# A change to a kernel

A Trainium2 kernel in raw Bass. Each change is traced through the code before it is run; then its result is given, and at the end why.

## The inputs

From the reference program:

~~~python
kernel_name = 'mk_audio_tower_d1_tok_audfeat256_r4_e6fe4e'
~~~

The reference program's inputs, by name, type and shape:

~~~text
x: float32 [8, 4, 256]
L0_tok_W1: float32 [64, 4]
L0_tok_b1: float32 [64]
L0_tok_W2: float32 [64, 64]
L0_tok_b2: float32 [64]
L0_tok_W3: float32 [64, 4]
L0_tok_b3: float32 [64]
L0_tok_W4: float32 [64, 64]
L0_tok_b4: float32 [64]
L0_attn_Wq: float32 [64, 64]
L0_attn_Wk: float32 [64, 64]
L0_attn_Wv: float32 [64, 64]
L0_attn_w_mlp: float32 [32]
L0_attn_b_mlp: float32 [1]
L0_ffn_Wg: float32 [64, 8]
L0_ffn_bg: float32 [8]
L0_ffn_W1: float32 [8, 64, 256]
L0_ffn_b1: float32 [8, 256]
L0_ffn_W2: float32 [8, 256, 64]
L0_ffn_b2: float32 [8, 64]
~~~

## The kernel

This version passes the check below. Parts that the changes do not touch are left out, as marked.

~~~python
from contextlib import ExitStack
from concourse import mybir
ALU = mybir.AluOpType
ACT = mybir.ActivationFunctionType
F32 = mybir.dt.float32
BF16 = mybir.dt.bfloat16
U32 = mybir.dt.uint32
B, DIN, L = 8, 4, 256
D, E, H = 64, 8, 256
G, DG = 2, 32
T = 8
EPS = 1e-5
P = 128
PAIRS = B // 2
TOK = 2 * L
TT = TOK // P
BLOCKS = 4
SLOTS = 32
# ... lines 19 to 100 stand in the diff
        self.blocks = range(2 * halves[0], 2 * halves[-1] + 2)
# ... lines 102 to 112 left out
def build(nc, xw, sel_d, tokw, ident_d, fold_d, iota_d, wa_d, wf_d, wd_d, b1_d, b2_d, bg_d, bm_d,
          wsc_d, gates_dram, out_d):
    with ExitStack() as ctx:
        def sb(name, shape, dt=F32):
            return ctx.enter_context(nc.sbuf_tensor(name, shape, dt))
        def sem(name):
            return ctx.enter_context(nc.semaphore(name))
        x_sb = sb("x_sb", [32 * GROUPS, 3, L])
        x_pc = sb("x_pc", [32 * GROUPS, 3, 3, L], BF16)
# ... lines 122 to 128 stand in the diff
        wa_sb = sb("wa_sb", [P, 3, P])
# ... lines 130 to 137 left out
        ones32 = sb("ones32", [P, 32])
        neg_half = sb("neg_half", [P, TT])
        euler = sb("euler", [P, TT])
        zeros = sb("zeros", [P, TOK], BF16)
# ... lines 142 to 157 stand in the diff
        nmx = sb("nmx", [P, 2 * BLOCKS])
# ... lines 159 to 178 left out
        o_sb = sb("o_sb", [P, TT, D])
# ... lines 180 to 198 stand in the diff
        def tiles(ap, u):
# ... lines 200 to 215 left out
            return ap.rearrange("p (b t) -> p b t", b=2)
# ... lines 217 to 223 stand in the diff
        rstd1_ready = sem("rstd1_ready"); rstd2_ready = sem("rstd2_ready")
        nbm_ready = sem("nbm_ready")
        xs_mm = sem("xs_mm"); xs_ready = sem("xs_ready")
        tok_mm = [[sem(f"tok_mm{i}{b}") for b in range(2)] for i in range(2)]
        tok_relu = [[sem(f"tok_relu{i}{b}") for b in range(2)] for i in range(2)]
        h1_mm = sem("h1_mm"); h1_ready = sem("h1_ready"); h1_stats = sem("h1_stats")
        xn1_ready = sem("xn1_ready"); xa_mm = sem("xa_mm"); xa_ready = sem("xa_ready")
        qk_mm = sem("qk_mm"); keys_mm = sem("keys_mm"); v_mm = sem("v_mm")
        qk_ready = sem("qk_ready"); v_ready = sem("v_ready")
        relu_dve = sem("relu_dve"); relu_act = sem("relu_act"); score_mm = sem("score_mm")
        score_kept = sem("score_kept"); nmx_ready = sem("nmx_ready"); exp_ready = sem("exp_ready")
        pt_mm = sem("pt_mm"); pt_ready = sem("pt_ready"); pv_mm = sem("pv_mm")
        att_ready = sem("att_ready"); att_t = sem("att_t"); h2_ready = sem("h2_ready")
# ... lines 237 to 244 left out
        dve_step = sem("dve_step"); pool_step = sem("pool_step")
# ... lines 246 to 341 left out
        def _(act):
            def stack_inputs(p):
                for b in range(2):
                    act.wait_ge(xs_mm, 2 * p + (b + 1 if p == 0 else 2))
# ... lines 346 to 379 stand in the diff
                        act.wait_ge(keys_mm, p + 1)
                for m in range(8 - ACT_TILES[p][g], 8):
# ... lines 382 to 388 stand in the diff
                    act.wait_ge(nmx_ready, k + 1)
                for qi in range(2):
# ... lines 391 to 393 left out
            def gelu(k, i):
# ... lines 395 to 402 left out
                nc.scalar.activation(hid[:, n % 8, 0:t], up_psum(k, i), ACT.Gelu,
                                     bias=b1[:, col:col + 1]).then_inc(gelu_ready, 1)
            def keep_wt(k):
# ... lines 406 to 408 left out
                if k == len(UNITS) - 1:
                    for half, src in enumerate((u.misc, u.xf_bank)):
                        nc.scalar.copy(wbc[:, u.pair % 2, 2 * half:2 * half + 2, u.gate_cols],
                                       bank[src][:].rearrange("p (e t) -> p e t", e=2)).then_inc(wbc_copied, 1)
# ... lines 413 to 415 left out
                nc.scalar.copy(wt_sb[:, 0:t], bank[u.misc][0:E, 0:t]).then_inc(wt_ready, 1)
# ... lines 417 to 423 stand in the diff
                        exps(k, u.blocks[i])
                    for i in due(n, u.pair, u.at, "act_gelu"):
# ... lines 426 to 428 left out
                for p in range(PAIRS):
# ... lines 430 to 437 stand in the diff
                        keep_qk(p)
                if 0 <= n < SLOTS * PAIRS:
                    if n % SLOTS == 0:
                        act.wait_ge(qk_ready, 2 * (n // SLOTS + 1))
                    relu_tiles(n)
        @block.vector
        def _(dve):
# ... lines 445 to 461 stand in the diff
                link(ins)
                for i in u.tiles:
                    ins = vec.bn_aggr(mv[:, k, i, :], stats[:, k, i, :])
                link(ins)
                return vec.tensor_scalar(tiles(rstd[:, k], u), tiles(mv[:, k], u)[:, :, 1], EPS, None, ALU.add)
            def stats1(p):
# ... lines 468 to 493 stand in the diff
                if n >= RING:
                    dve.wait_ge(score_mm, n - RING + 1)
# ... lines 496 to 503 stand in the diff
                if p >= 1:
# ... lines 505 to 530 left out
            def weigh(k):
                u = UNITS[k]
                n = P * len(u.halves)
                dve.wait_ge(pv_mm, k + 1)
# ... lines 535 to 539 left out
            def residual1(k):
                u = UNITS[k]
                dve.wait_ge(att_t, k + 1)
                if u.pair >= 2:
# ... lines 544 to 550 stand in the diff
                dve.wait_ge(h2_ready, k + 1)
                if u.pair >= 1:
                    dve.wait_ge(xn2_ready, u.pair)
                token_stats(h2[:, u.pair % 2], 1, u).then_inc(h2_stats, 1)
# ... lines 555 to 608 left out
            def weigh_expert(k, ep):
# ... lines 610 to 619 left out
                vec.scalar_tensor_tensor(product(k, ep), bank[DOWNB][:, 0:u.tok],
                                         b2[:, ep:ep + 1], wbc[:, u.pair % 2, ep, u.gate_cols],
                                         ALU.add, ALU.mult).then_inc(prod_ready, 1)
            def residual2(k):
# ... lines 624 to 631 left out
                    return
# ... lines 633 to 638 stand in the diff
            link(vec.tensor_tensor(x_sb[:, 0], x_sb[:, 0], x_pc[:, 0, 0], ALU.subtract))
            link(vec.tensor_copy(x_pc[:, 1, 0], x_sb[:, 0]))
# ... lines 641 to 644 left out
            dve.wait_ge(consts_set, 1)
            for n in range(FIRST, LAST):
# ... lines 647 to 649 left out
                for k, u in enumerate(UNITS):
# ... lines 651 to 668 left out
                    for _ in due(n, u.pair, u.at, "dve_out"):
# ... lines 670 to 677 stand in the diff
                        norm1(p)
                    for _ in due(n, p, TOKEN_AT[p], "dve_xa"):
# ... lines 680 to 682 left out
                if 0 <= n < SLOTS * PAIRS:
                    if n % SLOTS == 0:
                        dve.wait_ge(qk_ready, 2 * (n // SLOTS + 1))
                    relu_tiles(n)
        @block.tensor
        def _(pe):
            mm = nc.tensor.matmul
            def keep_warm(n):
                for _ in range(n):
                    mm(bank[DOWNB][:], zeros[:, 0:P], zeros[:], start=True, stop=True)
            def stack_inputs(p):
                if p == 0:
                    pe.wait_ge(xpc0_ready, 1)
                else:
# ... lines 697 to 703 stand in the diff
                    c = 1 + 2 * p + b
                    rows = slice(32 * (c % 3), 32 * (c % 3) + KR)
                    for i in range(3):
                        ins = mm(stack_psum(p, b), sel[rows, i, :], x_pc[rows, i, c // 3, :],
                                 start=(i == 0), stop=(i == 2))
# ... lines 709 to 752 stand in the diff
                if p == 0:
# ... lines 754 to 759 left out
            def project(p):
                if p == 0:
# ... lines 762 to 775 stand in the diff
                if p == 0:
# ... lines 777 to 783 stand in the diff
                if s == 0 and 4 * p + blk >= 2:
                    pe.wait_ge(score_kept, 4 * p + blk - 1)
                pe.wait_ge(relu_dve, n + 1)
# ... lines 787 to 792 left out
            def transpose_probs(k, blk):
                u = UNITS[k]
                pe.wait_ge(exp_ready, 4 * u.pair + blk + 1)
# ... lines 796 to 802 stand in the diff
                    pe.wait_ge(v_ready, PAIRS)
                    pe.wait_ge(qk_ready, 2 * PAIRS)
# ... lines 805 to 812 left out
            def attend(k):
# ... lines 814 to 816 left out
                pe.wait_ge(v_ready, u.pair + 1)
# ... lines 818 to 824 stand in the diff
                ins.then_inc(pv_mm, 1)
# ... lines 826 to 832 left out
            def transpose_xn2(k):
# ... lines 834 to 839 stand in the diff
                    pe.wait_ge(relu_act, SLOTS * PAIRS)
# ... lines 841 to 846 left out
            def gate(k):
# ... lines 848 to 855 stand in the diff
                    ins = mm(bank[u.misc][:, E * i:E * (i + 1)], xf[:, u.pair % 2, P * t:P * (t + 1)],
                             wf_sb[:, E * H // 2:], start=True, stop=True)
                ins.then_inc(gate_mm, 1)
            def transpose_gates(k):
                u = UNITS[k]
                pe.wait_ge(w_ready, k + 1)
                if k == len(UNITS) - 1:
                    for ep in range(E // 2):
                        dst = bank[(u.misc, u.xf_bank)[ep // 2]]
# ... lines 865 to 905 left out
            def fold_experts(k, ep):
# ... lines 907 to 919 left out
                for i in range(len(u.tiles)):
                    lhs = product(k, ep) if last_unit else acc
# ... lines 922 to 925 left out
# ... lines 926 to 932 stand in the diff
                for k, u in enumerate(UNITS):
                    for i in due(n, u.pair, u.at, "pe_probs"):
# ... lines 935 to 968 left out
def kernel(x, L0_tok_W1, L0_tok_b1, L0_tok_W2, L0_tok_b2, L0_tok_W3, L0_tok_b3, L0_tok_W4, L0_tok_b4,
# ... lines 970 to 974 left out
    f = lambda a: np.asarray(a)
# ... lines 976 to 1013 stand in the diff
    arrays["iota"] = np.tile(np.arange(E, dtype=np.float32), (P, 1))
    wv = f(L0_attn_Wv).reshape(DG, G, D).transpose(1, 0, 2).reshape(D, D)
    wa = np.zeros((P, 3, P), np.float32)
    for at in (0, 64):
# ... lines 1018 to 1046 left out
~~~

## The check

Each version is built for the chip and then run in the instruction-level simulator with its race detector on. The run must end, and the outputs must be finite and agree with the reference within bounds. A version can fail by a data race, a semaphore race, a deadlock, NaN or inf, wrong values, a read of memory that it has not written, or a refusal by the build. The simulator fills memory that was never written with NaN and refuses most reads of bytes that still belong to an earlier tile. The race detector takes semaphore waits and drains, with what follows from them, as order. Queue order serves between TensorE's matmuls and transposes, except in the row-tile case below; on another engine it does not order a compute instruction's write after an earlier compute instruction's read, whatever the distance. It also counts as data races, when nothing orders them, two engines on one PSUM bank and 32-partition quadrant, reads included; two matmuls from different row tiles of one tiling mode into one bank and quadrant; and two Pool instructions in which different Q7 cores both read or both write the same 16 partitions, the cores being counted from each operand's start partition. A wait on an engine's compute instruction covers its earlier compute instructions. Most reads of SBUF or PSUM bytes last written under another tensor's name are refused, padding included.

## Change 1, to the kernel above

~~~diff
--- before.py
+++ after.py
@@ -19,82 +19,83 @@
 KEYS_FROM = 3
 RING = 6
 LAG = 3
-KR = 11
-KX = 3 * 3 * 8 + 3 * 3
-WX = 256
+KR = 7
+KP = 3 * 3 * 4 + 3 * 3
+KX = 64 + KP
+WX = 128
 GROUPS = 3
 HT = H // P
 EULER = 2.718281828459045
 TOKEN_AT = [
     dict(
-        pe_stack=(-31,), pe_step=(-30, -29, -20, -20, -20, -13, -13, -11), pe_out=(-10,), pe_xa=(-6,),
-        pe_project=(-3,), act_stack=(-32,), act_step=(-28, -25, -22, -15, -15, -15, -15, -12),
-        act_out=(-8,), act_qk=(0,), dve_step=(-26, -26, -23, -22, -21, -19, -18, -16), dve_stats=(-9,),
-        dve_xa=(-2,), dve_v=(0,), pool_norm=(-5,), pe_values=(-3,), pe_keys=(1,), dve_norm=(-7,)),
+        pe_stack=(-26,), pe_step=(-21, -21, -21, -16, -16, -14, -12, -9), pe_out=(-8,), pe_xa=(-3,),
+        pe_project=(-2,), act_stack=(-27,), act_step=(-25, -24, -22, -20, -19, -18, -7, -5), act_out=(-3,),
+        act_qk=(0,), dve_step=(-16, -16, -16, -16, -14, -13, -12, -9), dve_stats=(-6,), dve_xa=(-2,),
+        dve_v=(-1,), pool_norm=(-10,), pe_values=(-2,), pe_keys=(3,), dve_norm=(-4,)),
     dict(
-        pe_stack=(-59,), pe_step=(-50, -43, -40, -39, -39, -39, -39, -38), pe_out=(-31,), pe_xa=(-20,),
-        pe_project=(-10,), act_stack=(-56,), act_step=(-45, -41, -38, -38, -37, -37, -36, -36),
-        act_out=(-30,), act_qk=(-10,), dve_step=(-49, -46, -46, -40, -40, -39, -35, -33), dve_stats=(-27,),
-        dve_xa=(-10,), dve_v=(-8,), pool_norm=(-36,), pool_inputs=(-43,), pe_values=(-9,), pe_keys=(2,),
+        pe_stack=(-49,), pe_step=(-47, -43, -41, -38, -38, -37, -36, -35), pe_out=(-31,), pe_xa=(-22,),
+        pe_project=(-16,), act_stack=(-52,), act_step=(-42, -39, -36, -35, -35, -35, -35, -34),
+        act_out=(-31,), act_qk=(-14,), dve_step=(-45, -42, -41, -41, -37, -37, -35, -34), dve_stats=(-29,),
+        dve_xa=(-20,), dve_v=(-14,), pool_norm=(-20,), pool_inputs=(-55,), pe_values=(-16,), pe_keys=(3,),
         dve_norm=(-25,)),
     dict(
-        pe_stack=(-61,), pe_step=(-60, -58, -57, -53, -52, -51, -50, -47), pe_out=(-43,), pe_xa=(-39,),
-        pe_project=(-36,), act_stack=(-63,), act_step=(-60, -58, -56, -53, -51, -50, -49, -46),
-        act_out=(-43,), act_qk=(-34,), dve_step=(-61, -58, -55, -54, -52, -50, -47, -45), dve_stats=(-41,),
-        dve_xa=(-37,), dve_v=(-29,), pool_norm=(-39,), pe_values=(-36,), pe_keys=(1,), dve_norm=(-39,)),
+        pe_stack=(-62,), pe_step=(-61, -58, -55, -54, -53, -50, -48, -45), pe_out=(-43,), pe_xa=(-35,),
+        pe_project=(-29,), act_stack=(-61,), act_step=(-60, -58, -55, -53, -51, -50, -46, -43),
+        act_out=(-41,), act_qk=(-19,), dve_step=(-60, -58, -56, -55, -52, -51, -48, -46), dve_stats=(-41,),
+        dve_xa=(-32,), dve_v=(-18,), pool_norm=(-49,), pe_values=(-22,), pe_keys=(0,), dve_norm=(-38,)),
     dict(
-        pe_stack=(-62,), pe_step=(-61, -59, -55, -53, -49, -45, -43, -42), act_stack=(-61,),
-        act_step=(-61, -57, -53, -50, -49, -46, -46, -39),
-        dve_step=(-60, -55, -55, -54, -48, -44, -43, -37), pe_out=(-38,), act_out=(-33,), dve_stats=(-29,),
-        pool_norm=(-41,), pe_xa=(-28,), dve_xa=(-26,), pe_project=(-27,), act_qk=(-24,), pe_values=(-12,),
-        dve_v=(-2,), pe_keys=(-1,), dve_norm=(-28,))]
-FREED = {2: 1, 3: 3}
+        pe_stack=(-77,), pe_step=(-72, -68, -67, -63, -62, -60, -56, -55), act_stack=(-75,),
+        act_step=(-71, -67, -65, -63, -60, -59, -57, -55),
+        dve_step=(-71, -69, -67, -64, -63, -59, -57, -54), pe_out=(-54,), act_out=(-52,), dve_stats=(-52,),
+        pool_norm=(-69,), pe_xa=(-50,), dve_xa=(-50,), pe_project=(-48,), act_qk=(-44,), pe_values=(-46,),
+        dve_v=(-45,), pe_keys=(2,), dve_norm=(-51,))]
+FREED = {2: 1, 3: 2}
 WARM_UP, WARM_STACK, WARM_STEP = 17, 3, 1
-KEEP_AT = [(14, 24, 34, 34), (15, 23, 29, 36), (16, 22, 35, 35), (14, 17, 29, 34)]
+KEEP_AT = [(15, 24, 33, 33), (13, 23, 34, 36), (16, 26, 35, 35), (14, 17, 33, 36)]
 ACT_TILES = [
-    (6, 1, 1, 1, 1, 7, 2, 7, 2, 2, 7, 2, 7, 5, 3, 5, 5, 1, 2, 7, 6, 1, 1, 7, 5, 1, 6, 3, 3, 2, 3, 4),
-    (2, 4, 3, 6, 1, 2, 5, 5, 2, 2, 3, 7, 5, 6, 7, 4, 5, 6, 2, 1, 1, 7, 2, 5, 1, 4, 1, 1, 2, 6, 1, 7),
-    (2, 6, 1, 7, 1, 1, 3, 5, 4, 4, 1, 4, 1, 6, 7, 7, 6, 4, 3, 7, 4, 3, 2, 1, 1, 1, 4, 4, 5, 4, 2, 1),
-    (2, 1, 7, 6, 5, 1, 4, 1, 2, 1, 2, 7, 7, 7, 7, 5, 6, 2, 2, 1, 2, 4, 6, 4, 1, 5, 2, 3, 3, 6, 2, 6)]
+    (3, 1, 1, 7, 4, 5, 5, 3, 2, 2, 1, 6, 4, 5, 5, 3, 1, 2, 5, 1, 5, 5, 1, 7, 1, 6, 5, 3, 2, 6, 1, 7),
+    (2, 4, 3, 1, 6, 2, 6, 5, 6, 4, 2, 6, 7, 6, 7, 2, 1, 4, 6, 4, 4, 5, 1, 2, 4, 3, 3, 2, 5, 1, 2, 6),
+    (1, 3, 3, 7, 1, 2, 4, 4, 1, 7, 1, 4, 6, 2, 5, 7, 7, 3, 7, 2, 6, 1, 1, 2, 1, 6, 2, 4, 2, 3, 4, 2),
+    (1, 1, 7, 5, 1, 4, 1, 7, 4, 5, 1, 4, 5, 7, 5, 6, 5, 1, 3, 1, 1, 4, 1, 6, 5, 1, 6, 1, 2, 3, 4, 7)]
 UNIT_AT = [
     dict(
-        pe_probs=(37, 39, 40, 41), pe_attend=(42,), pe_att_t=(45,), pe_xf=(51,), pe_gate=(53,),
-        pe_gates_t=(58,), pe_up=(54, 56, 58, 60, 65, 66, 67, 68), pe_down=(62, 66, 67, 72), pe_fold=(80,),
-        act_exp=(37, 37, 37, 37),
-        act_gelu=(55, 55, 56, 56, 58, 58, 62, 63, 65, 65, 67, 67, 69, 69, 70, 71), act_wt=(59,),
-        dve_neg=(35,), dve_pt=(38, 39, 40, 41), dve_weigh=(43,), dve_resid=(46,), dve_xf=(50,),
-        dve_top=(55,), dve_gates=(55,), dve_prod=(65, 67, 70, 77), dve_out=(80,), pool_norm=(34,),
-        pool_exp=(45,), pool_sum=(47, 47, 60, 69), dve_norm=(48,)),
+        pe_probs=(38, 39, 41, 42), pe_attend=(42,), pe_att_t=(44,), pe_xf=(50,), pe_gate=(53,),
+        pe_gates_t=(57,), pe_up=(53, 56, 57, 60, 63, 66, 67, 68), pe_down=(62, 66, 67, 76), pe_fold=(80,),
+        act_exp=(38, 38, 38, 38),
+        act_gelu=(54, 54, 56, 56, 57, 58, 62, 62, 65, 65, 67, 67, 69, 69, 72, 72), act_wt=(57,),
+        dve_neg=(34,), dve_pt=(37, 38, 41, 42), dve_weigh=(43,), dve_resid=(46,), dve_xf=(50,),
+        dve_top=(53,), dve_gates=(55,), dve_prod=(65, 67, 70, 78), dve_out=(80,), pool_norm=(28,),
+        pool_exp=(32,), pool_sum=(66, 69, 76, 78), dve_norm=(47,)),
     dict(
-        pe_probs=(37, 37, 39, 40), pe_attend=(43,), pe_att_t=(47,), pe_xf=(51,), pe_gate=(52,),
-        pe_gates_t=(55,), pe_up=(52, 55, 56, 57, 59, 63, 64, 67), pe_down=(56, 63, 67, 68), pe_fold=(77,),
-        act_exp=(37, 37, 37, 37),
-        act_gelu=(52, 52, 53, 53, 55, 57, 59, 59, 60, 61, 62, 66, 67, 67, 68, 68), act_wt=(54,),
-        dve_neg=(36,), dve_pt=(38, 39, 42, 43), dve_weigh=(45,), dve_resid=(47,), dve_xf=(50,),
-        dve_top=(51,), dve_gates=(53,), dve_prod=(62, 66, 69, 75), dve_out=(78,), pool_norm=(45,),
-        pool_exp=(47,), pool_sum=(65, 69, 70, 74), dve_norm=(48,)),
+        pe_probs=(36, 38, 39, 43), pe_attend=(44,), pe_att_t=(47,), pe_xf=(51,), pe_gate=(52,),
+        pe_gates_t=(55,), pe_up=(52, 55, 56, 57, 60, 64, 66, 67), pe_down=(56, 65, 68, 70), pe_fold=(79,),
+        act_exp=(37, 38, 39, 39),
+        act_gelu=(52, 52, 53, 53, 56, 57, 58, 59, 62, 62, 66, 66, 67, 67, 68, 68), act_wt=(54,),
+        dve_neg=(36,), dve_pt=(38, 39, 42, 44), dve_weigh=(46,), dve_resid=(47,), dve_xf=(50,),
+        dve_top=(52,), dve_gates=(53,), dve_prod=(63, 66, 69, 76), dve_out=(78,), pool_norm=(49,),
+        pool_exp=(51,), pool_sum=(64, 71, 73, 73), dve_norm=(48,)),
     dict(
-        pe_probs=(37, 39, 41, 41), pe_attend=(43,), pe_att_t=(45,), pe_xf=(51,), pe_gate=(52,),
-        pe_gates_t=(53,), pe_up=(52, 53, 54, 56, 60, 62, 63, 64), pe_down=(54, 62, 63, 68), pe_fold=(71,),
-        act_exp=(36, 36, 39, 43),
-        act_gelu=(52, 52, 53, 53, 55, 55, 59, 59, 61, 61, 62, 63, 65, 65, 65, 67), act_wt=(53,),
-        dve_neg=(36,), dve_pt=(39, 40, 41, 42), dve_weigh=(43,), dve_resid=(45,), dve_xf=(49,),
-        dve_top=(50,), dve_gates=(50,), dve_prod=(59, 60, 65, 69), dve_out=(71,), pool_norm=(49,),
-        pool_exp=(57,), pool_sum=(59, 62, 62, 68), dve_norm=(48,)),
+        pe_probs=(37, 38, 40, 41), pe_attend=(42,), pe_att_t=(46,), pe_xf=(51,), pe_gate=(52,),
+        pe_gates_t=(53,), pe_up=(52, 53, 54, 57, 60, 62, 63, 65), pe_down=(54, 62, 63, 69), pe_fold=(71,),
+        act_exp=(36, 36, 37, 39),
+        act_gelu=(53, 53, 54, 54, 55, 56, 58, 59, 61, 61, 61, 61, 64, 64, 64, 64), act_wt=(54,),
+        dve_neg=(35,), dve_pt=(37, 40, 41, 42), dve_weigh=(44,), dve_resid=(45,), dve_xf=(49,),
+        dve_top=(50,), dve_gates=(50,), dve_prod=(59, 61, 67, 70), dve_out=(79,), pool_norm=(41,),
+        pool_exp=(46,), pool_sum=(56, 56, 59, 67), dve_norm=(48,)),
     dict(
-        pe_probs=(20, 22), pe_attend=(25,), pe_att_t=(28,), pe_xf=(32,), pe_gate=(33,), pe_gates_t=(36,),
-        pe_up=(33, 35, 36, 39, 40, 42, 43, 46), pe_down=(38, 42, 44, 48), pe_fold=(56,), act_exp=(19, 19),
-        act_gelu=(35, 35, 35, 36, 44, 44, 44, 45, 45, 45, 45, 45, 45, 45, 45, 45), act_wt=(39,),
-        dve_neg=(17,), dve_pt=(20, 24), dve_weigh=(26,), dve_resid=(27,), dve_xf=(31,), dve_top=(32,),
-        dve_gates=(36,), dve_prod=(40, 41, 51, 55), dve_out=(69,), pool_norm=(27,), pool_exp=(30,),
-        pool_sum=(40, 60, 65, 68), dve_norm=(28,)),
+        pe_probs=(20, 25), pe_attend=(27,), pe_att_t=(31,), pe_xf=(33,), pe_gate=(34,), pe_gates_t=(37,),
+        pe_up=(34, 36, 37, 39, 41, 42, 43, 44), pe_down=(38, 42, 43, 46), pe_fold=(53,), act_exp=(20, 20),
+        act_gelu=(33, 37, 37, 37, 42, 42, 42, 42, 44, 44, 44, 44, 44, 44, 44, 44), act_wt=(40,),
+        dve_neg=(17,), dve_pt=(23, 24), dve_weigh=(29,), dve_resid=(32,), dve_xf=(34,), dve_top=(35,),
+        dve_gates=(37,), dve_prod=(39, 40, 42, 49), dve_out=(51,), pool_norm=(25,), pool_exp=(34,),
+        pool_sum=(44, 45, 50, 58), dve_norm=(34,)),
     dict(
-        pe_probs=(36, 38), pe_attend=(39,), pe_att_t=(40,), pe_xf=(45,), pe_gate=(46,), pe_gates_t=(53,),
-        pe_up=(46, 47, 48, 48, 51, 57, 58, 59), pe_down=(49, 58, 61, 64), pe_fold=(62, 73, 74, 76),
-        act_exp=(37, 41), act_gelu=(45, 45, 50, 50, 50, 51, 51, 51, 51, 52, 63, 63, 65, 67, 67, 72),
-        act_wt=(54,), dve_neg=(34,), dve_pt=(37, 37), dve_weigh=(39,), dve_resid=(40,), dve_xf=(50,),
-        dve_top=(54,), dve_gates=(57,), dve_prod=(58, 66, 70, 71), dve_out=(75,), pool_norm=(47,),
-        pool_exp=(62,), dve_norm=(42,))]
+        pe_probs=(37, 38), pe_attend=(40,), pe_att_t=(41,), pe_xf=(43,), pe_gate=(44,), pe_gates_t=(52,),
+        pe_up=(44, 45, 46, 46, 56, 57, 63, 63), pe_down=(47, 60, 64, 65), pe_fold=(64, 66, 68, 68),
+        act_exp=(38, 40), act_gelu=(44, 44, 44, 44, 44, 55, 55, 55, 56, 56, 56, 56, 57, 61, 62, 69),
+        act_wt=(55,), dve_neg=(36,), dve_pt=(38, 38), dve_weigh=(38,), dve_resid=(39,), dve_xf=(47,),
+        dve_top=(48,), dve_gates=(49,), dve_prod=(54, 57, 59, 59), dve_out=(67,), pool_norm=(38,),
+        pool_exp=(52,), dve_norm=(41,))]
 class Unit:
     def __init__(self, pair, halves, at, misc, xf_bank, fold_bank):
         self.pair, self.halves, self.at = pair, halves, at
@@ -122,7 +123,7 @@
         sel_f = sb("sel_f", [32 * GROUPS, 6 * KX])
         sel = sb("sel", [32 * GROUPS, 6, KX], BF16)
         ws = sb("ws", [KX, WX], BF16)
-        tokw_sb = sb("tokw_sb", [P, 2 * P])
+        tokw_sb = sb("tokw_sb", [P, 2 * D])
         ident = sb("ident", [P, P])
         fold = sb("fold", [P, P])
         iota8 = sb("iota8", [P, E])
@@ -142,16 +143,16 @@
         xs = sb("xs", [KX, 2, TOK], BF16)
         state = sb("state", [P, 2, 2, L + 1])
         last = sb("last", [P, 2, 2, L + 1])
-        h1 = sb("h1", [P, 3, TT, D])
+        h1 = sb("h1", [P, PAIRS, TT, D])
         stats = sb("stats", [P, 2, TT, 6])
         mv = sb("mv", [P, 2, TT, 2])
         rstd = sb("rstd", [P, 2, TT])
         xn1 = sb("xn1", [P, 2, 2, D])
         xn2 = sb("xn2", [P, TT, 2, D])
-        xa = sb("xa", [P, 2, L])
-        q_sb = sb("q_sb", [P, 3, L])
-        nk_sb = sb("nk_sb", [P, 3, L])
-        v_sb = sb("v_sb", [P, 3, TT, G, DG])
+        xa = sb("xa", [P, PAIRS, L])
+        q_sb = sb("q_sb", [P, PAIRS, L])
+        nk_sb = sb("nk_sb", [P, PAIRS, L])
+        v_sb = sb("v_sb", [P, PAIRS, TT, G, DG])
         relu_ring = sb("relu_ring", [P, RING, 4, 2, L])
         sc_sb = sb("sc_sb", [P, 2 * BLOCKS, L])
         mx = sb("mx", [P, 2 * BLOCKS])
@@ -180,19 +181,13 @@
         bank = [ctx.enter_context(nc.psum_tensor(f"bank{i}", [P, 512], F32)) for i in range(8)]
         SCORE, KEYB, UPB, DOWNB = (0, 1), 3, (4, 5), 6
         def tokb(p):
-            return ((2, 3), (4, 5), (2, 7), (2, 2))[p]
+            return ((2, 3), (4, 5), (2, 6), (4, 5))[p]
         def values_bank(p):
             return 7 if p == 0 else tokb(p)[1]
-        def joint(p):
-            return p == PAIRS - 1
-        def tok_psum(p, b, t):
-            if joint(p):
-                return bank[tokb(p)[0]][:].rearrange("p (b l) -> p b l", b=2)
-            return bank[SCORE[b] if p == 0 and t % 2 else tokb(p)[b]][:, 0:L]
+        def tok_psum(p, r, t):
+            return bank[SCORE[r] if p == 0 and t % 2 else tokb(p)[r]][:, 0:L]
         def stack_psum(p, b):
             return bank[SCORE[0] if p == 0 and b == 1 else tokb(p)[0]][0:KX, L * b:L * (b + 1)]
-        def tok_batches(p, b):
-            return slice(0, 2) if joint(p) else b
         def up_psum(k, i):
             banks = UPB + SCORE if k == len(UNITS) - 1 else UPB
             return bank[banks[i % len(banks)]][:, 0:UNITS[k].tok]
@@ -217,7 +212,7 @@
         ld_x = sem("ld_x"); ld_sel = sem("ld_sel"); ld_tok = sem("ld_tok")
         ld_wa = sem("ld_wa"); ld_att = sem("ld_att")
         ld_ffn = sem("ld_ffn")
-        consts_set = sem("consts_set"); zeros_set = sem("zeros_set")
+        consts_set = sem("consts_set"); zeros_set = sem("zeros_set"); corner_set = sem("corner_set")
         sel_ready = sem("sel_ready"); ws_mm = sem("ws_mm")
         ws_ready = sem("ws_ready")
         xpc0_ready = sem("xpc0_ready"); xpc_ready = sem("xpc_ready")
@@ -346,34 +341,28 @@
                     nc.scalar.copy(xs[:, p % 2, L * b:L * (b + 1)], stack_psum(p, b)).then_inc(xs_ready, 1)
             def tok_step(p, t):
                 act.wait_ge(tok_mm[p % 2][0], T * (p // 2) + t + 1)
-                src, bs = tok_psum(p, 0, t), tok_batches(p, 0)
+                src = tok_psum(p, 0, t)
                 if t < T - 1:
-                    nc.scalar.activation(state[:, p % 2, bs, 1:L + 1], src,
+                    nc.scalar.activation(state[:, p % 2, 0, 1:L + 1], src, ACT.Relu).then_inc(tok_relu[p % 2][0], 1)
+                else:
+                    nc.scalar.activation(last[0:64, p % 2, 0, 1:L], src[0:64, 0:L - 1],
                                          ACT.Relu).then_inc(tok_relu[p % 2][0], 1)
-                else:
-                    nc.scalar.activation(last[0:64, p % 2, bs, 1:L], src[0:64, ..., 0:L - 1],
-                                         ACT.Relu).then_inc(tok_relu[p % 2][0], 1)
-                    nc.scalar.activation(last[64:128, p % 2, bs, L - 2::-1], src[64:128, ..., 0:L - 1],
+                    nc.scalar.activation(last[64:128, p % 2, 0, L - 2::-1], src[64:128, 0:L - 1],
                                          ACT.Relu).then_inc(tok_relu[p % 2][0], 1)
             def token_out(p):
                 act.wait_ge(h1_mm, p + 1)
-                if p >= 3:
-                    act.wait_ge(h2_ready, p - 2)
-                nc.scalar.activation(h1[:, p % 3],
-                                     bank[tokb(p)[0]][:].rearrange("p (t c) -> p t c", c=P)[:, :, 0:D], ACT.Relu
-                                     ).then_inc(h1_ready, 1)
+                nc.scalar.activation(h1[:, p].rearrange("p t d -> p (t d)"), bank[tokb(p)[0]][:, 0:TT * D],
+                                     ACT.Relu).then_inc(h1_ready, 1)
             def keep_qk(p):
                 act.wait_ge(qk_mm, p + 1)
-                if p >= 3:
-                    act.wait_ge(relu_dve, SLOTS * (p - 2))
                 src = bank[tokb(p)[0]]
-                nc.scalar.copy(q_sb[:, p % 3, :], src[:, 0:L]).then_inc(qk_ready, 1)
-                nc.scalar.mul(nk_sb[:, p % 3, :], src[:, L:2 * L], -1.0).then_inc(qk_ready, 1)
+                nc.scalar.copy(q_sb[:, p, :], src[:, 0:L]).then_inc(qk_ready, 1)
+                nc.scalar.mul(nk_sb[:, p, :], src[:, L:2 * L], -1.0).then_inc(qk_ready, 1)
             def relu_tiles(n):
                 p, g = n // SLOTS, n % SLOTS
                 if n >= RING:
                     act.wait_ge(score_mm, n - RING + 1)
-                keys, scale = nk_sb[:, p % 3, :], 1.0
+                keys, scale = nk_sb[:, p, :], 1.0
                 if g >= KEYS_FROM:
                     keys, scale = bank[KEYB][:, 0:L], -1.0
                     if g == KEYS_FROM:
@@ -382,7 +371,7 @@
                     j, qi = m // 2, m % 2
                     q = (g // 8) * 64 + qi * 32 + j * 8 + g % 8
                     ins = nc.scalar.activation(relu_ring[:, n % RING, j, qi, :], keys, ACT.Relu,
-                                               bias=q_sb[:, p % 3, q:q + 1], scale=scale)
+                                               bias=q_sb[:, p, q:q + 1], scale=scale)
                 ins.then_inc(relu_act, 1)
             def exps(k, blk):
                 if blk == UNITS[k].blocks[0]:
@@ -417,7 +406,8 @@
             act.wait_ge(ld_sel, 16)
             nc.scalar.copy(sel[:].rearrange("k s n -> k (s n)"), sel_f[:]).then_inc(sel_ready, 1)
             act.wait_ge(ws_mm, 1)
-            nc.scalar.copy(ws[:], bank[tokb(0)[1]][0:KX, 0:WX]).then_inc(ws_ready, 1)
+            nc.scalar.copy(ws[:, 0:D], bank[tokb(0)[1]][0:KX, 0:D]).then_inc(ws_ready, 1)
+            nc.scalar.copy(ws[0:64, D:2 * D], bank[tokb(0)[1]][0:64, D:2 * D]).then_inc(ws_ready, 1)
             for n in range(FIRST, LAST):
                 for k, u in enumerate(UNITS):
                     for i in due(n, u.pair, u.at, "act_exp"):
@@ -430,8 +420,7 @@
                     for _ in due(n, p, TOKEN_AT[p], "act_stack"):
                         stack_inputs(p)
                     for t in due(n, p, TOKEN_AT[p], "act_step"):
-                        if not joint(p) or t % 2 == 1:
-                            tok_step(p, t)
+                        tok_step(p, t)
                     for _ in due(n, p, TOKEN_AT[p], "act_out"):
                         token_out(p)
                     for _ in due(n, p, TOKEN_AT[p], "act_qk"):
@@ -445,17 +434,16 @@
             link = chain(dve, dve_step)
             vec = nc.vector
             def tok_step(p, t):
-                b = 0 if joint(p) else 1
-                dve.wait_ge(tok_mm[p % 2][b], T * (p // 2) + t + 1)
-                src, bs = tok_psum(p, b, t), tok_batches(p, b)
+                dve.wait_ge(tok_mm[p % 2][1], T * (p // 2) + t + 1)
+                src = tok_psum(p, 1, t)
                 if t < T - 1:
-                    vec.tensor_scalar(state[:, p % 2, bs, 1:L + 1], src, 0.0, None,
-                                      ALU.max).then_inc(tok_relu[p % 2][b], 1)
+                    vec.tensor_scalar(state[:, p % 2, 1, 1:L + 1], src, 0.0, None,
+                                      ALU.max).then_inc(tok_relu[p % 2][1], 1)
                 else:
-                    vec.tensor_scalar(last[0:64, p % 2, bs, 1:L], src[0:64, ..., 0:L - 1], 0.0, None,
-                                      ALU.max).then_inc(tok_relu[p % 2][b], 1)
-                    vec.tensor_scalar(last[64:128, p % 2, bs, L - 2::-1], src[64:128, ..., 0:L - 1], 0.0, None,
-                                      ALU.max).then_inc(tok_relu[p % 2][b], 1)
+                    vec.tensor_scalar(last[0:64, p % 2, 1, 1:L], src[0:64, 0:L - 1], 0.0, None,
+                                      ALU.max).then_inc(tok_relu[p % 2][1], 1)
+                    vec.tensor_scalar(last[64:128, p % 2, 1, L - 2::-1], src[64:128, 0:L - 1], 0.0, None,
+                                      ALU.max).then_inc(tok_relu[p % 2][1], 1)
             def token_stats(src, k, u=UNITS[0]):
                 for i in u.tiles:
                     ins = vec.bn_stats(stats[:, k, i, :], src[:, i, :])
@@ -468,26 +456,21 @@
                 dve.wait_ge(h1_ready, p + 1)
                 if p >= 1:
                     dve.wait_ge(xn1_ready, p)
-                token_stats(h1[:, p % 3], 0).then_inc(h1_stats, 1)
+                token_stats(h1[:, p], 0).then_inc(h1_stats, 1)
             def norm1(p):
                 dve.wait_ge(rstd1_ready, p + 1)
                 if p >= 1:
                     dve.wait_ge(xa_mm, p)
                 for i in range(TT):
-                    ins = vec.tensor_scalar(xn1[:, i % 2, i // 2, :], h1[:, p % 3, i, :], mv[:, 0, i, 0:1],
+                    ins = vec.tensor_scalar(xn1[:, i % 2, i // 2, :], h1[:, p, i, :], mv[:, 0, i, 0:1],
                                             rstd[:, 0, i:i + 1], ALU.subtract, ALU.mult)
                 ins.then_inc(xn1_ready, 1)
             def keep_xa(p):
                 dve.wait_ge(xa_mm, p + 1)
-                if p >= 2:
-                    dve.wait_ge(v_mm, p - 1)
-                    dve.wait_ge(keys_mm, p - 1)
-                vec.tensor_copy(xa[:, p % 2], bank[tokb(p)[1]][:, 0:L]).then_inc(xa_ready, 1)
+                vec.tensor_copy(xa[:, p], bank[tokb(p)[1]][:, 0:L]).then_inc(xa_ready, 1)
             def keep_v(p):
                 dve.wait_ge(v_mm, p + 1)
-                if p >= 3:
-                    dve.wait_ge(pv_mm, p - 2)
-                vec.tensor_copy(v_sb[:, p % 3].rearrange("p t g d -> p (t g d)"),
+                vec.tensor_copy(v_sb[:, p].rearrange("p t g d -> p (t g d)"),
                                 bank[values_bank(p)][:, 0:TT * D]).then_inc(v_ready, 1)
             def relu_tiles(n):
                 p, g = n // SLOTS, n % SLOTS
@@ -496,8 +479,8 @@
                 for m in range(8 - ACT_TILES[p][g]):
                     j, qi = m // 2, m % 2
                     q = (g // 8) * 64 + qi * 32 + j * 8 + g % 8
-                    ins = vec.tensor_scalar(relu_ring[:, n % RING, j, qi, :], nk_sb[:, p % 3, :],
-                                            q_sb[:, p % 3, q:q + 1], 0.0, ALU.add, ALU.max)
+                    ins = vec.tensor_scalar(relu_ring[:, n % RING, j, qi, :], nk_sb[:, p, :],
+                                            q_sb[:, p, q:q + 1], 0.0, ALU.add, ALU.max)
                 ins.then_inc(relu_dve, 1)
             def keep_scores(p, blk):
                 dve.wait_ge(score_mm, SLOTS * p + 8 * (blk + 1))
@@ -544,7 +527,7 @@
                     dve.wait_ge(out_ready, u.pair - 1)
                 for i, half in enumerate(u.halves):
                     src = bank[u.misc][:, P * i:P * i + P].rearrange("p (b g d) -> p b g d", b=2, g=G)
-                    old = h1[:, u.pair % 3].rearrange("p (b h) (d g) -> p h b g d", h=2, g=G)[:, half]
+                    old = h1[:, u.pair].rearrange("p (b h) (d g) -> p h b g d", h=2, g=G)[:, half]
                     new = h2[:, u.pair % 2].rearrange("p (b h) (d g) -> p h b g d", h=2, g=G)[:, half]
                     ins = vec.tensor_tensor(new, src, old, ALU.add)
                 ins.then_inc(h2_ready, 1)
@@ -633,6 +616,7 @@
                 vec.tensor_tensor(tiles(o_sb[:], u),
                                   bank[u.fold_bank][:, 0:u.tok].rearrange("p (t c) -> p t c", c=P)[:, :, 0:D],
                                   tiles(h2[:, u.pair % 2], u), ALU.add).then_inc(out_ready, 1)
+            vec.memset(ws[64:KX, D:2 * D], 0.0).then_inc(corner_set, 1)
             vec.memset(zeros[:], 0.0).then_inc(zeros_set, 1)
             dve.wait_ge(ld_x, 16)
             link(vec.tensor_copy(x_pc[:, 0, 0], x_sb[:, 0]))
@@ -670,8 +654,7 @@
                         residual2(k)
                 for p in range(PAIRS):
                     for t in due(n, p, TOKEN_AT[p], "dve_step"):
-                        if not joint(p) or t % 2 == 0:
-                            tok_step(p, t)
+                        tok_step(p, t)
                     for _ in due(n, p, TOKEN_AT[p], "dve_stats"):
                         stats1(p)
                     for _ in due(n, p, TOKEN_AT[p], "dve_norm"):
@@ -697,7 +680,7 @@
                     pe.wait_ge(xpc_ready, 1)
                     if p >= 2:
                         pe.wait_ge(qk_ready, 2 * FREED[p])
-                        pe.wait_ge(v_ready, 1)
+                        pe.wait_ge(v_ready, FREED[p])
                 for b in range(2):
                     if p >= 1 and b == 1:
                         pe.wait_ge(xs_mm, 2 * p + 1)
@@ -709,44 +692,57 @@
                     ins.then_inc(xs_mm, 1)
                 if p == 0:
                     keep_warm(WARM_STACK)
+            def inputs_term(p, t, start):
+                ins = []
+                for c in range(2):
+                    for r in range(2):
+                        b, back = (r, c) if t % 2 else (c, r)
+                        x = xs[64 * r:64 * r + KP, p % 2, L * b:L * (b + 1)]
+                        ins.append(mm(tok_psum(p, r, t)[64 * c:64 * c + 64], ws[64 * r:64 * r + KP, 0:D],
+                                      x[:, ::-1] if back else x, start=start, stop=not start or t == 0))
+                return ins[2:]
+            def state_term(p, t, c, start):
+                return [mm(tok_psum(p, r, t)[64 * c:64 * c + 64], tokw_sb[64 * r:64 * r + 64, 0:D],
+                           state[64 * r:64 * r + 64, p % 2, c, 0:L], start=start, stop=not start) for r in range(2)]
             def tok_step(p, t):
-                def inputs_term(b, t):
-                    rhs = xs[:, p % 2, :] if joint(p) else xs[:, p % 2, b * L:(b + 1) * L]
-                    dst = bank[tokb(p)[0]][:] if joint(p) else tok_psum(p, b, t)
-                    return mm(dst, ws[:, 0:P], rhs, start=(p == 0 or t == 0), stop=(p > 0 or t == 0))
-                def state_term(b):
-                    return mm(tok_psum(p, b, t), tokw_sb[:, 0:P], state[:, p % 2, tok_batches(p, b), 0:L],
-                              start=(p > 0), stop=(p == 0))
-                if t == 0 and p == 0:
-                    pe.wait_ge(ws_ready, 1)
-                for b in range(1 if joint(p) else 2):
-                    if t == 0:
-                        pe.wait_ge(xs_ready, 2 * p + (b + 1 if p == 0 else 2))
-                        inputs_term(b, 0).then_inc(tok_mm[p % 2][b], 1)
-                        if p == 0 and b == 1:
-                            keep_warm(WARM_STEP)
-                        continue
-                    if p == 0 and t == 1:
-                        inputs_term(b, 1)
-                        if b == 0:
-                            pe.wait_ge(ld_tok, 32)
-                            pe.wait_ge(consts_set, 1)
-                    pe.wait_ge(tok_relu[p % 2][b], (T + 1) * (p // 2) + t)
+                mine = tok_mm[p % 2]
+                if t == 0:
                     if p == 0:
-                        state_term(b).then_inc(tok_mm[p % 2][b], 1)
-                        if t < T - 1:
-                            inputs_term(b, t + 1)
-                    else:
-                        state_term(b)
-                        inputs_term(b, t).then_inc(tok_mm[p % 2][b], 1)
+                        pe.wait_ge(ws_ready, 1)
+                    pe.wait_ge(xs_ready, 2 * (p + 1))
+                    done = inputs_term(p, 0, True)
+                    done[0].then_inc(mine[0], 1)
+                    done[1].then_inc(mine[1], 1)
+                    if p == 0:
+                        keep_warm(WARM_STEP)
+                        inputs_term(p, 1, True)
+                        pe.wait_ge(ld_tok, 32)
+                        pe.wait_ge(consts_set, 1)
+                    return
+                if p > 0:
+                    pe.wait_ge(tok_relu[p % 2][1], (T + 1) * (p // 2) + t)
+                for c in range(2):
+                    if p == 0 or c == 0:
+                        pe.wait_ge(tok_relu[p % 2][c], (T + 1) * (p // 2) + t)
+                    done = state_term(p, t, c, p > 0)
+                if p > 0:
+                    done = inputs_term(p, t, False)
+                done[0].then_inc(mine[0], 1)
+                done[1].then_inc(mine[1], 1)
+                if p == 0 and t < T - 1:
+                    inputs_term(p, t + 1, True)
             def token_out(p):
-                for b in range(1 if joint(p) else 2):
+                if p == 0:
+                    pe.wait_ge(ws_ready, 2)
+                    pe.wait_ge(corner_set, 1)
+                for b in range(2):
                     pe.wait_ge(tok_relu[p % 2][b], (T + 1) * (p // 2 + 1))
                 for b in range(2):
                     for h in range(2):
-                        dst = bank[tokb(p)[0]][:, P * (2 * b + h):P * (2 * b + h + 1)]
-                        mm(dst, last[:, p % 2, b, P * h:P * (h + 1)], tokw_sb[:, P:2 * P], start=True, stop=False)
-                        ins = mm(dst, xs[:, p % 2, b * L + P * h:b * L + P * (h + 1)], ws[:, P:2 * P],
+                        i = 2 * b + h
+                        dst = bank[tokb(p)[0]][:, D * i:D * (i + 1)]
+                        mm(dst, last[:, p % 2, b, P * h:P * (h + 1)], tokw_sb[:, D:2 * D], start=True, stop=False)
+                        ins = mm(dst, xs[:, p % 2, b * L + P * h:b * L + P * (h + 1)], ws[:, D:2 * D],
                                  start=False, stop=True)
                 ins.then_inc(h1_mm, 1)
             def transpose_xn1(p):
@@ -762,14 +758,12 @@
                     pe.wait_ge(ld_att, 32)
                 pe.wait_ge(xa_ready, p + 1)
                 for c in range(2):
-                    ins = mm(bank[tokb(p)[0]][:, L * c:L * (c + 1)], wa_sb[:, c, :], xa[:, p % 2, :],
+                    ins = mm(bank[tokb(p)[0]][:, L * c:L * (c + 1)], wa_sb[:, c, :], xa[:, p, :],
                              start=True, stop=True)
                 ins.then_inc(qk_mm, 1)
             def project_values(p):
-                if joint(p):
-                    pe.wait_ge(qk_ready, 2 * (p + 1))
                 for h in range(2):
-                    ins = mm(bank[values_bank(p)][:, P * h:P * (h + 1)], xa[:, p % 2, P * h:P * (h + 1)],
+                    ins = mm(bank[values_bank(p)][:, P * h:P * (h + 1)], xa[:, p, P * h:P * (h + 1)],
                              wa_sb[:, 2, :], start=True, stop=True)
                 ins.then_inc(v_mm, 1)
             def project_keys(p):
@@ -777,7 +771,7 @@
                     pe.wait_ge(xa_ready, 1)
                 else:
                     pe.wait_ge(relu_act, SLOTS * p)
-                mm(bank[KEYB][:, 0:L], wa_sb[:, 1, :], xa[:, p % 2, :], start=True, stop=True).then_inc(keys_mm, 1)
+                mm(bank[KEYB][:, 0:L], wa_sb[:, 1, :], xa[:, p, :], start=True, stop=True).then_inc(keys_mm, 1)
             def scores(n):
                 p, g = n // SLOTS, n % SLOTS
                 blk, s = g // 8, g % 8
@@ -796,7 +790,7 @@
                 if blk != u.blocks[0]:
                     pe.wait_ge(pt_ready, 4 * u.pair + blk)
                 elif k == 0:
-                    pe.wait_ge(v_ready, 3)
+                    pe.wait_ge(v_ready, 1)
                 elif u.pair < PAIRS - 1:
                     pe.wait_ge(wt_ready, k)
                 elif k == len(UNITS) - 2:
@@ -818,7 +812,7 @@
                 for part in range(2):
                     for kh in range(2):
                         for r in range(4):
-                            lhs = v_sb[:, u.pair % 3, 2 * kh + r // 2, r % 2, :] if part == 0 else ones32[:]
+                            lhs = v_sb[:, u.pair, 2 * kh + r // 2, r % 2, :] if part == 0 else ones32[:]
                             ins = mm(bank[u.misc][32 * r:32 * r + 32, L * part:L * part + n], lhs,
                                      pt[:, kh, r, u.blocks[0]:u.blocks[-1] + 1].rearrange("p b q j -> p (b q j)"),
                                      start=(kh == 0), stop=(kh == 1))
@@ -834,6 +828,8 @@
                 u = UNITS[k]
                 pe.wait_ge(xn2_ready, k + 1)
                 if u.xf_bank == DOWNB:
+                    if k == 0:
+                        pe.wait_ge(v_ready, 3)
                     if k >= 1:
                         pe.wait_ge(out_ready, k)
                 elif k == len(UNITS) - 2:
@@ -848,8 +844,8 @@
                 u = UNITS[k]
                 if k == 0:
                     pe.wait_ge(ld_ffn, 16 * 7)
-                    pe.wait_ge(qk_ready, 4)
-                    pe.wait_ge(v_ready, 2)
+                    pe.wait_ge(qk_ready, 2 * PAIRS)
+                    pe.wait_ge(v_ready, PAIRS)
                 pe.wait_ge(xf_ready, k + 1)
                 pe.wait_ge(h2_ready, k + 1)
                 for i, t in enumerate(u.tiles):
@@ -926,7 +922,7 @@
             pe.wait_ge(sel_ready, 1)
             pe.wait_ge(xpc0_ready, 1)
             for j in range(3):
-                ins = mm(bank[tokb(0)[1]][0:KX, 0:WX], sel[0:KR, 3 + j, :], x_pc[0:KR, j, 0, :],
+                ins = mm(bank[tokb(0)[1]][0:KX, 0:WX], sel[0:KR, 3 + j, :], x_pc[0:KR, j, 0, 0:WX],
                          start=(j == 0), stop=(j == 2))
             ins.then_inc(ws_mm, 1)
             for n in range(FIRST, LAST):
@@ -976,38 +972,34 @@
     x, W1, W2, W3, W4 = f(x), f(L0_tok_W1), f(L0_tok_W2), f(L0_tok_W3), f(L0_tok_W4)
     arrays = {}
     w = np.zeros((KR, WX), np.float32)
-    w[0:4, 0:64] = W1.T
-    w[4:8, 64:128] = W1.T
-    for at in (0, 64):
-        w[0:4, 128 + at:192 + at] = W3.T
-        w[8, at:at + 64] = f(L0_tok_b1)
-        w[9, at:at + 64] = f(L0_tok_b2)
-        w[8, 128 + at:192 + at] = f(L0_tok_b3)
-        w[9:11, 128 + at:192 + at] = f(L0_tok_b4)
+    w[0:4, 0:D] = W1.T
+    w[4, 0:D] = f(L0_tok_b1)
+    w[5, 0:D] = f(L0_tok_b2)
+    w[0:4, D:2 * D] = W3.T
+    w[4, D:2 * D] = f(L0_tok_b3)
+    w[5:7, D:2 * D] = f(L0_tok_b4)
     xw = np.zeros((GROUPS, 32, 3, L), np.float32)
-    xw[0, 0:KR, 0] = w
+    xw[0, 0:KR, 0, 0:WX] = w
     for b in range(B):
         c = 1 + b
         xw[c % 3, 0:4, c // 3] = x[b]
-        xw[c % 3, 4:8, c // 3] = x[b, :, ::-1]
-        xw[c % 3, 8:KR, c // 3] = 1
+        xw[c % 3, 4:KR, c // 3] = 1
     arrays["xw"] = xw.reshape(32 * GROUPS, 3, L)
     sel = np.zeros((GROUPS, 32, 6, KX), np.float32)
-    for j in range(3):
-        for i in range(3):
-            for r in range(8):
-                sel[:, r, i, 24 * i + 8 * j + r] = 1
-                sel[:, r, 3 + j, 24 * i + 8 * j + r] = 1
-        for r in range(3):
-            sel[:, 8 + r, 0, 72 + 3 * j + r] = 1
-            sel[:, 8 + r, 3 + j, 72 + 3 * j + r] = 1
+    for at in (0, 64):
+        for j in range(3):
+            for i in range(3):
+                for r in range(4):
+                    sel[:, r, i, at + 12 * i + 4 * j + r] = 1
+                    sel[:, r, 3 + j, at + 12 * i + 4 * j + r] = 1
+            for r in range(3):
+                sel[:, 4 + r, 0, at + 36 + 3 * j + r] = 1
+                sel[:, 4 + r, 3 + j, at + 36 + 3 * j + r] = 1
     arrays["sel"] = sel.reshape(32 * GROUPS, -1)
-    tokw = np.zeros((P, 2 * P), np.float32)
-    tokw[0:64, 0:64] = W2.T
-    tokw[64:128, 64:128] = W2.T
+    tokw = np.zeros((P, 2 * D), np.float32)
     for r in (0, 64):
-        for c in (128, 192):
-            tokw[r:r + 64, c:c + 64] = W4.T
+        tokw[r:r + 64, 0:D] = W2.T
+        tokw[r:r + 64, D:2 * D] = W4.T
     arrays["tokw"] = tokw
     arrays["ident"] = np.eye(P, dtype=np.float32)
     arrays["fold"] = np.tile(np.eye(D, dtype=np.float32), (2, 2))
~~~

### Trace

1. Hunks in order.
 - Constants: KR=7, KP=45, KX=109, WX=128, new slot tables, FREED={2:1,3:2}.
 - tokw_sb shrinks. h1, xa, q_sb, nk_sb and v_sb get PAIRS slots.
 - tokb becomes (2,3),(4,5),(2,6),(4,5), and `joint` goes.
 - New semaphore corner_set; ACT copies ws in two pieces.
 - ACT and DVE tok_step take bank r=0 and r=1 for every pair. Reuse waits are removed.
 - DVE memsets `ws[64:KX, D:2*D]`.
 - PE tok_step becomes 64x64 tiles, and token_out packs 64-column outputs.
 - Waits change in transpose_probs, transpose_xn2 and gate. Host arrays are rebuilt.

2. Stacked rows. sel puts x part i with weight part j at `at + 12*i + 4*j + r`, and biases at `at + 36 + 3*j + r`. The last index is 64+36+6+2=108, inside KX=109. Rows 45 to 63 have zero sel columns, so the matmul writes zeros there: xs and ws are written on all 109 rows. For ws, `sel[..., 3+j, :]` picks part j on the same rows, so the products pair all nine parts. Ones rows 4:7 meet b1, b2, 0 in columns 0:D and b3, b4, b4 in D:2*D. Two b4 are right for two summed directions.

3. Would token_out double the input, since xs now holds it twice? Its K is 109 rows against `ws[:, D:2*D]`. Rows 64:109 there are the memset zeros, and ACT writes only `ws[0:64, D:2*D]`. PE waits `ws_ready, 2` and `corner_set, 1`. The two writers touch disjoint bytes, so the term is counted once.

4. Layout across steps. At t=0, c is the batch and r the direction: bank r, half c holds (b=c, back=r). ACT stores bank 0 to state index 0, DVE bank 1 to index 1. state_term reads `state[64*r.., p % 2, c]` into bank r, half c, so the new (r,c) is the old (bank c, half r) = (b=r, back=c). inputs_term at odd t uses `(r, c)`: it agrees. At t=2 it swaps back. At t=7, odd, bank r is batch r and half 1 is reversed, which is what `last[64:128, p % 2, 0, L - 2::-1]` and DVE's index 1 expect. The values agree.

5. Operands. ws and xs both start at 64*r with 45 rows; tokw_sb and state both start at 64*r with 64; outputs start at 0 or 64. The Trainium skill requires tile positions to match start partitions at multiples of 32, which holds. `x[:, ::-1]` is a step of -1 on a free dimension, partitions still in dim 0. The Trainium skill does not say a moving operand needs a positive step.

6. Row tiles in one bank? The bank is chosen by r, so row tile 0 writes only bank r=0 and row tile 64 only r=1. c selects partitions. The skill's PSUM page says different row tiles must not share a bank at once; here none do. Flags: for p=0, inputs start and state finishes; for p>0, the reverse. `start` on half 1 clears quadrants 2 and 3 only, leaving half 0's sum. At t=0, `stop` is true. In token_out each 64-column group closes before the next starts.

7. Is a relu allowed to overwrite state too early? The order is c0r0, c0r1, c1r0, c1r1. tok_mm[0] rides on c1r0 and ACT overwrites index 0, whose readers are c0r0 and c0r1, both earlier. Bank 0's writers are c0r0 and c1r0. tok_mm[1] rides on c1r1, the last. The TensorE page has matmuls completing in program order, so both waits cover their needs. For p>0 the increments ride on inputs_term's last two, later still.

8. p=0 start. inputs_term(0,0) writes banks 2 and 3; bank 3 is read by both ws copies, and only `ws_ready, 1` is waited. However `xs_ready, 2` is also waited, and those ACT copies follow both ws copies. It also frees bank 2, and bank 0 before inputs_term(0,1). At t=1 PE waits both relu counts at 1, then writes inputs for t=2 into banks 2,3, read by relu 0. At t=7 no further input is issued.

9. Counts. Each relu stream gives 7+2=9 per pair. Pair 3, parity 1, starts at 9 on both indices, because pair 1 now, as before, increments both. token_out(3) waits 18 on both: reached.

10. Banks across pairs. p=2 takes bank 2 after `qk_ready, 2` and `v_ready, 1`; bank 6 has only PE warm-up writes before. p=3 takes 4,5 after `qk_ready, 4` and `v_ready, 2`. Bank 6 then goes to xf: `if k == 0: pe.wait_ge(v_ready, 3)`. UPB is 4,5, and gate waits `qk_ready, 2 * PAIRS` and `v_ready, PAIRS`. values_bank(3)=5, whose xa copy was awaited by project, issued earlier (48 against 50). transpose_probs now waits `v_ready, 1`: only p=0's values use bank 7. The UNITS bank assignments are left out, so which bank unit 0 uses rests on unseen lines.

11. Removed waits. h1, xa, q_sb, nk_sb and v_sb are indexed by p everywhere printed, including attend and residual1. No slot is reused, so their reuse waits have nothing left to guard.

12. Deadlock, early slots. PE p=0 steps run at -21,-21,-21,-16,-16,-14,-12,-9; p=1 at -15,-11,-9,-6,-6,-5,-4,-3. ACT at -20 waits for PE t=3 at -16, which needs ACT t=2 (-22) and DVE t=2 (-16), and stack(1) at -17, which waits for no ACT slot beyond those: closed. DVE at -9 waits for p=1 t=3, PE -6; PE must first pass token_out(0) at -8, needing ACT t=7 at -5 and DVE t=7, earlier in DVE's -9. ACT -5 needs only PE -9. Then PE -6 needs ACT p=1 t=2 at -4, which needs PE -9. DVE stats at -6 needs ACT token_out at -3, ahead of p=1's steps there. The chain advances.

13. Middle and late. p=2: PE 3..19, ACT 4..21, out 21, xa 29/32, project 35, values 42/46. p=3: PE 24..41, out 42, xa 46, project 48, qk 52, v 51, before gate at 53. DVE 27 waits PE 28 and ACT 39 waits PE 40, within the ring and LAG slack. Pool blocks at 27 until stats at 44, and unit 0's next Pool work needs DVE 47. At 121 Pool blocks for unit 3's statistics after 128, ahead of unit 2's later sums; DVE's products up to 125 precede it. What product slots DVE awaits is left out.

14. Space grows about 6 KiB per partition (five buffers +6 KiB, sel +1 KiB, tokw and ws smaller); the total cannot be formed.

15. Weighing: no printed line fails. The riskiest new access is the two row tiles writing accumulators side by side, closed by `tok_psum(p, r, t)` giving each r its own bank. What remains is unseen bank assignment, space and late slot order. The forecast is a pass.

Verdict before the run: it passes the check (chance of passing: 77 in 100).

### Result

The version passed the check. It also gave the right result on a Trainium2 chip.

## Why change 1 passed

A near version failed with a data race:

~~~text
PsumBankConflict: PSUM bank conflict (core 0): PE WRITE(bank5) and the earlier DVE READ(bank5) both use PSUM bank 5, partitions 0-31, and nothing orders them: the earlier instruction is DVE instruction #15 and engine PE is only synchronized with DVE instructions through #14.
Prior Instruction I-1211 : DVE TensorScalarPtr wait:S[tok_mm11]>=1 out=[dt.float32@state_set+772:[[1028, 128], [1, 256]]] in=[dt.float32@bank5_set:[[512, 128], [1, 256]], 0] op0=AluOpType.max reverse0=False op1=AluOpType.bypass reverse1=False apply_transpose=False is_tensor_scalar_addr=False is_scalar_tensor_tensor=False is_tensor_tensor_scan=False negate_second_output=False  update:S[tok_relu11]++1
[cut]
~~~

From that version to this one (the hunks that bear on the fault; one other is left out):

~~~diff
--- before.py
+++ after.py
@@ -720,6 +720,9 @@
                         pe.wait_ge(consts_set, 1)
                     return
+                if p > 0:
+                    pe.wait_ge(tok_relu[p % 2][1], (T + 1) * (p // 2) + t)
                 for c in range(2):
-                    pe.wait_ge(tok_relu[p % 2][c], (T + 1) * (p // 2) + t)
+                    if p == 0 or c == 0:
+                        pe.wait_ge(tok_relu[p % 2][c], (T + 1) * (p // 2) + t)
                     done = state_term(p, t, c, p > 0)
                 if p > 0:
~~~

The weak place is a pair after the first. For `p > 0`, `tok_psum` returns the same two banks at every step, and `state_term(p, t, 0, True)` opens both of them because it loops over `r`. Its `r = 1` matmul therefore overwrites the bank that DVE's relu of step t-1 reads. The line that keeps this right is `if p > 0: pe.wait_ge(tok_relu[p % 2][1], (T + 1) * (p // 2) + t)`, placed before the loop; `c == 0` adds the wait on ACT's index 0.

The near version waited `tok_relu[p % 2][c]` inside the loop, so its c = 0 matmuls waited only for ACT. The message fits: `tok_mm11` at 1 is parity 1, r = 1, step 0. Offset 772 is 3*257+1, and `bank5` is `tokb(1)[1]`. The PE write is cut off, but is likely c = 0, r = 1 of step 1, since the conflict is on partitions 0-31. The new tables do not supply this order.

Pair 0 alternates banks by `t % 2`, and its next `inputs_term` follows both waits. The earlier kernel waited per `b` before writing that `b`'s bank. The rule is the PSUM page's: two engines on one bank and quadrant need an order.

The trace in hindsight. One number in step 13 does not fit the printed lines: it has unit 0's next Pool work need DVE 47, which is that unit's `dve_norm` slot, while `token_stats` for `h2_stats` stands in `residual1`, at `dve_resid` 46; the conclusion there is unchanged. The forecast rests mainly on steps 6 to 8, but the deciding risk is missing. Step 7 tests whether a relu may overwrite `state` too early and what `tok_mm` covers; step 8 tests bank reuse for p=0 only. Neither asks whether PE may reopen bank r = 1 for p > 0 before DVE has read it, and the early `tok_relu[p % 2][1]` wait is never quoted. Step 15 names the row tiles as riskiest instead; that point is sound but is not what broke nearby. The pass settles the doubts over unseen bank assignment in step 10, space in step 14 and slot order in steps 12 and 13. Step 13's Pool and product claims, and step 10's unit 0 bank, rested on left-out lines.

To carry over. When a matmul loop is regrouped so that one trip writes several PSUM banks, check before its first write that every bank's earlier reader has been awaited, not only the reader whose SBUF result that trip consumes. Check separately the pairs that reuse one bank each step and those that alternate.
